# A change to a kernel

A Trainium2 kernel in Tile. Each change is traced through the code before it is run; then its result is given, and at the end why.

## The kernel

This version passes the check below.

~~~python
from collections import defaultdict
from contextlib import ExitStack
import concourse.bass as bass
import concourse.tile as tile
from concourse import mybir
from concourse.bass import ts
from concourse.masks import make_identity
from concourse._compat import with_exitstack
FP = mybir.dt.float32
FR = mybir.dt.float32r
AF = mybir.ActivationFunctionType
ALU = mybir.AluOpType
AX = mybir.AxisListType
EPS = 1e-5
BIG = 1e30
P = 128
T = 512
C = 512
DH = 16
H = C // DH
W = DH + 1
NB = T // P
NC = C // P
NG = H // 4
WIDTH = H * W + 32 - W + 1
STEPS = 6
MM = 1.0
TR = 0.15
M1 = 0.27
S_SETS = [[(3, 0, 512)], [(2, 0, 384), (0, 384, 128)], [(1, 0, 256)]]
ST_SETS = [[(0, 0, 512)], [(3, 0, 128), (1, 128, 384)], [(2, 0, 256)]]
class InOrder:
    def __init__(self, tc, engine):
        self.tc, self.engine = tc, engine
    def __getattr__(self, name):
        f = getattr(self.engine, name)
        def call(*args, **kwargs):
            return self.tc.keep_in_program_order(f(*args, **kwargs))
        return call
class Block:
    def __init__(self, tc, ctx, a):
        self.tc, self.a = tc, a
        nc = self.nc = tc.nc
        self.pe = InOrder(tc, nc.tensor)
        self.dve = InOrder(tc, nc.vector)
        self.act = InOrder(tc, nc.scalar)
        self.pool = InOrder(tc, nc.gpsimd)
        self.sp = InOrder(tc, nc.sync)
        self.B = a["x"].shape[0]
        self.F = a["wd"].shape[0]
        self.NF = self.F // P
        pool = lambda name, **k: ctx.enter_context(tc.tile_pool(name=name, **k))
        self.const = pool("const", bufs=1)
        self.work = pool("work", bufs=2)
        self.small = pool("small", bufs=5)
        self.dram = pool("dram", bufs=1, space=bass.MemoryType.DRAM)
        self.ps_s = pool("ps_s", bufs=1, space=bass.MemoryType.PSUM)
        self.ps_t = pool("ps_t", bufs=1, space=bass.MemoryType.PSUM)
        self.ps_av = pool("ps_av", bufs=1, space=bass.MemoryType.PSUM)
        self.ps_d = pool("ps_d", bufs=3, space=bass.MemoryType.PSUM)
        self.todo = defaultdict(list)
        self.step = 0
        self.exact = False
        for name in "xts xns xnts x1s x2ts kts qts nms pts avs ots ocs rcs wts hts wfs yas xrs pieces".split():
            setattr(self, name, {})
        self.constants()
    def tile(self, shape, tag, bufs=None, pool=None, dtype=FP):
        kw = {} if bufs is None else {"bufs": bufs}
        return (pool or self.work).tile(shape, dtype, tag=tag, name=tag, **kw)
    def psum(self, name):
        return self.ps_d.tile([P, 512], FP, tag="d", name=name)
    def later(self, steps, f, *args):
        self.todo[self.step + steps].append((f, args))
    def constants(self):
        nc, a, con = self.nc, self.a, self.const
        for tb in range(2):
            self.load_x(0, tb)
        self.load_w(0, "q")
        self.load_w(0, "k")
        self.ident = con.tile([P, P], FP, tag="ident", name="ident")
        make_identity(nc, self.ident)
        self.neghalf = con.tile([P, 1], FP, tag="neghalf", name="neghalf")
        nc.gpsimd.memset(self.neghalf, -0.5)
        self.row = {}
        for name in ("bv", "bo", "dscale"):
            self.row[name] = con.tile([P, C], FP, tag=name, name=name)
            nc.scalar.dma_start(out=self.row[name], in_=a[name].partition_broadcast(P))
        self.col = {}
        for name in ("bq", "bk", "gs", "us"):
            self.col[name] = con.tile(list(a[name].shape), FP, tag=name, name=name)
            nc.scalar.dma_start(out=self.col[name], in_=a[name])
        self.cos = con.tile([P, T], FP, tag="cos", name="cos")
        self.sin = con.tile([P, T], FP, tag="sin", name="sin")
        nc.scalar.dma_start(out=self.cos, in_=a["cos"])
        nc.scalar.dma_start(out=self.sin, in_=a["sin"])
        self.gh = con.tile([P, self.NF], FP, tag="gh", name="gh")
        self.gu = con.tile([P, self.NF], FP, tag="gu", name="gu")
        nc.vector.tensor_scalar_mul(self.gh, self.col["gs"], 0.5)
        nc.vector.tensor_tensor(self.gu, self.gh, self.col["us"], ALU.mult)
        self.mask = con.tile([P, 2 * P], FP, tag="mask", name="mask")
        nc.gpsimd.memset(self.mask, 0.0)
        for i in range(2):
            m = self.mask[:, ts(i, P)]
            nc.gpsimd.affine_select(
                out=m, in_=m, compare_op=ALU.is_ge, fill=-BIG, base=0, pattern=[[-1, P]], channel_multiplier=1
            )
        self.v17 = []
        for i in range(2):
            t = con.tile([P, NB, WIDTH], FP, tag=f"v17_{i}", name=f"v17_{i}")
            nc.gpsimd.memset(t, 0.0)
            nc.gpsimd.memset(t[:, :, DH : H * W : W], 1.0)
            self.v17.append(t)
        one = self.tile([16, T], "y", bufs=2)
        nc.vector.memset(one, 1.0)
        self.qd, self.kd, self.od, self.rd = [], [], [], []
        for par in range(2):
            for c in range(NC):
                q = self.dram.tile([9 * DH, T], FP, tag=f"qd{par}{c}", name="qd")
                k = self.dram.tile([8 * W + DH, T], FP, tag=f"kd{par}{c}", name="kd")
                nc.scalar.dma_start(out=q[8 * DH :, :], in_=one)
                nc.scalar.dma_start(out=k[0 : 8 * W, :].rearrange("(h w) t -> h w t", w=W)[:, DH, :], in_=one[0:8, :])
                nc.scalar.dma_start(out=k[8 * W :, :], in_=one)
                self.qd.append(q)
                self.kd.append(k)
                self.od.append(self.dram.tile([8 * 32, T], FP, tag=f"od{par}{c}", name="od"))
                self.rd.append(self.dram.tile([8, T], FP, tag=f"rd{par}{c}", name="rd"))
        self.wgs = self.dram.tile([self.NF, P, 2, NC, P], FP, tag="wgs", name="wgs")
        self.wds = self.dram.tile([self.F, C], FP, tag="wds", name="wds")
        self.wd = con.tile([P, self.NF, C], FR, tag="wd", name="wd")
        self.odd = con.tile([P, self.NF + (self.NF + 1) // 2], FP, tag="odd", name="odd")
        self.flag = con.tile([1, 1], mybir.dt.int32, tag="flag", name="flag")
        self.ones = con.tile([P, 1], FP, tag="ones", name="ones")
        nc.vector.memset(self.ones, 1.0)
    def check_weights(self):
        a = self.a
        def compare(i, w, r):
            junk = self.tile(list(w.shape), "pt", bufs=4)
            self.dve.scalar_tensor_tensor(
                junk, w, 1.0, r, ALU.mult, ALU.not_equal, accum_out=self.odd[:, i : i + 1]
            )
        def gate_up(f):
            w = self.tile([P, 2 * NC * P], "wf", bufs=3)
            self.sp.dma_start(out=w, in_=a["wgu"][f].rearrange("p w c j -> p (w c j)"))
            r = self.tile([P, 2 * NC * P], "pt", bufs=4, dtype=FR)
            self.act.copy(r, w)
            compare(f, w, r)
            self.later(1, lambda: self.sp.dma_start(out=self.wgs[f].rearrange("p w c j -> p (w c j)"), in_=r.bitcast(FP)))
        def down(i):
            k = min(2, self.NF - 2 * i)
            w = self.tile([P, 2, C], "wf", bufs=3)
            self.sp.dma_start(
                out=w[:, 0:k, :], in_=a["wd"][2 * i * P : (2 * i + k) * P, :].rearrange("(f p) c -> p f c", p=P)
            )
            r = self.wd[:, 2 * i : 2 * i + k, :]
            self.act.copy(r, w[:, 0:k, :])
            compare(self.NF + i, w[:, 0:k, :], r)
        def total():
            n = self.small.tile([P, 1], FP, tag="ln_ve", name="odd_sum")
            self.dve.reduce_sum(out=n, in_=self.odd, axis=AX.X)
            p = self.psum("pm")
            self.pe.matmul(p[0:1, 0:1], n, self.ones, start=True, stop=True)
            self.dve.tensor_copy(self.flag, p[0:1, 0:1])
        return (
            [lambda f=f: gate_up(f) for f in range(self.NF)]
            + [lambda i=i: down(i) for i in range((self.NF + 1) // 2)]
            + [total]
        )
    def load_x(self, b, tb):
        t = self.tile([P, C], "x", bufs=2)
        self.sp.dma_start(out=t, in_=self.a["x"][b, ts(tb, P), :])
        self.xts[b, tb] = t
    def load_w(self, b, name):
        t = self.tile([P, NC, C], "w", bufs=2)
        self.sp.dma_start(out=t, in_=self.a["w" + name].rearrange("(k p) n -> p k n", p=P))
        self.wts[b, name] = t
    def stats(self, src):
        st = self.small.tile([P, 6], FP, tag="ln_st", name="ln_st")
        mv = self.small.tile([P, 2], FP, tag="ln_mv", name="ln_mv")
        ve = self.small.tile([P, 1], FP, tag="ln_ve", name="ln_ve")
        rstd = self.small.tile([P, 1], FP, tag="ln_rstd", name="ln_rstd")
        self.dve.bn_stats(out=st, in_=src)
        self.dve.bn_aggr(out=mv, in_=st)
        self.dve.tensor_scalar_add(ve, mv[:, 1:2], EPS)
        self.pool.tensor_tensor(rstd, ve, self.neghalf, ALU.pow)
        return mv[:, 0:1], rstd
    def scaled(self, out, src, mr):
        self.dve.tensor_scalar(out, src, mr[0], mr[1], ALU.subtract, ALU.mult)
    def turn(self, tiles, key, tb, to, big):
        st = {}
        def go(c):
            if c == 0:
                st["p"] = self.psum("px")
            self.pe.transpose(st["p"][:, ts(c, P)], tiles[key, tb][:, ts(c, P)], self.ident)
            if c == NC - 1:
                del tiles[key, tb]
                p = st["p"].rearrange("p (c t) -> p c t", c=NC)
                if big == "xntf" and self.exact:
                    if tb == 0:
                        to[key] = [self.tile([P, NC, T], big + i, bufs=1, dtype=FR) for i in ("", "l")]
                    hi, lo = (t[:, :, ts(tb, P)] for t in to[key])
                    self.act.copy(hi, p)
                    self.dve.tensor_tensor(lo, p, hi, ALU.subtract)
                    return
                if tb == 0:
                    to[key] = self.tile([P, NC, T], big, bufs=1)
                self.act.copy(to[key][:, :, ts(tb, P)], p)
        return [(TR, lambda c=c: go(c)) for c in range(NC)]
    def product(self, name, n, lhs, rhs, tail, cost=MM):
        st = {}
        def go(i):
            if i == 0:
                st["p"] = self.psum(name)
            self.pe.matmul(st["p"], lhs(i), rhs(i), start=(i == 0), stop=(i == n - 1))
            if i == n - 1:
                tail(st["p"])
        return [(cost, lambda i=i: go(i)) for i in range(n)]
    def norm_1(self, b, tb):
        xt = self.xts.pop((b, tb))
        mr = self.stats(xt)
        def rest():
            xn = self.tile([P, C], "xn", bufs=3)
            self.scaled(xn, xt, mr)
            self.xns[("a", b), tb] = xn
            if tb + 2 < NB:
                self.load_x(b, tb + 2)
        return rest
    def v_block(self, b, tb):
        def tail(p):
            self.dve.tensor_tensor(
                self.v17[b % 2][:, tb, 0 : H * W].rearrange("p (h w) -> p h w", w=W)[:, :, 0:DH],
                p.rearrange("p (h d) -> p h d", d=DH),
                self.row["bv"].rearrange("p (h d) -> p h d", d=DH),
                ALU.add,
            )
        return self.product("pv", NC, lambda c: self.xnts["a", b][:, c, ts(tb, P)], lambda c: self.wts[b, "v"][:, c, :], tail)
    def qk_block(self, b, name, c):
        bias = self.col["b" + name]
        st = {}
        def tail(p):
            ya = st["a"] = self.tile([P, T], "ya", bufs=2)
            ys = st["s"] = self.tile([P, T], "ys", bufs=2)
            for h in range(2):
                i, o = slice(64 * h, 64 * h + 64), slice(64 - 64 * h, 128 - 64 * h)
                self.act.activation(ys[o, :], p[i, :], AF.Identity, bias=bias[i, c : c + 1])
            self.dve.scalar_tensor_tensor(ya, p, bias[:, c : c + 1], self.cos, ALU.add, ALU.mult)
            self.pool.tensor_tensor(ys, ys, self.sin, ALU.mult)
        def rest():
            ya, ys = st["a"], st["s"]
            self.dve.tensor_tensor(ya, ya, ys, ALU.add)
            d, w = (self.qd, DH) if name == "q" else (self.kd, W)
            d = d[(b % 2) * NC + c][0 : 8 * w, :].rearrange("(h w) t -> h w t", w=w)
            for h in range(2):
                self.sp.dma_start(out=d[:, 8 * h : 8 * h + 8, :], in_=ya[64 * h : 64 * h + 64, :])
        return self.product(
            "p" + name, NC, lambda i: self.wts[b, name][:, i, ts(c, P)], lambda i: self.xnts["a", b][:, i, :], tail
        ), rest
    def o_block(self, b, tb):
        st = {}
        def tail(p):
            x1 = st["x1"] = self.tile([P, C], "x1", bufs=4)
            self.dve.tensor_tensor(x1, p, self.row["bo"], ALU.add)
            st["mr"] = self.stats(x1)
        def rest_1():
            x1 = self.x1s[b, tb] = st["x1"]
            self.scaled(x1, x1, st["mr"])
            self.pool.tensor_tensor(x1, x1, self.xrs.pop((b, tb)), ALU.add)
        def rest_2():
            st["mr"] = self.stats(st["x1"])
        def rest_3():
            xn = self.tile([P, C], "xn", bufs=3)
            self.scaled(xn, st["x1"], st["mr"])
            self.xns[("f", b), tb] = xn
        return self.product(
            "po", NC, lambda c: self.ocs[b, c][:, ts(tb, P)], lambda c: self.wts[b, "o"][:, c, :], tail
        ), rest_1, rest_2, rest_3
    def load_xr(self, b, tb):
        t = self.tile([P, C], "xr", bufs=2)
        self.sp.dma_start(out=t, in_=self.a["x"][b, ts(tb, P), :])
        self.xrs[b, tb] = t
    def load_wf(self, b, f):
        if self.exact:
            t = self.tile([P, 2, NC, P], "wf", bufs=3, dtype=FR)
            self.sp.dma_start(out=t.bitcast(FP), in_=self.wgs[f])
        else:
            t = self.tile([P, 2, NC, P], "wf", bufs=3)
            self.sp.dma_start(out=t, in_=self.a["wgu"][f])
        self.wfs[b, f] = t
    def gate_up(self, b, f):
        st = {}
        def tail_g(p):
            st["g"] = p
            sg = st["sg"] = self.tile([P, T], "sg", bufs=2)
            self.act.activation(sg, p, AF.Tanh, scale=self.gh[:, f : f + 1])
            self.dve.scalar_tensor_tensor(sg, sg, 1.0, p, ALU.add, ALU.mult)
        def tail_u(p):
            if f == 0:
                self.hts[b] = self.tile([P, self.NF, T], "ht", bufs=1)
            self.dve.scalar_tensor_tensor(self.hts[b][:, f, :], p, self.gu[:, f : f + 1], st["sg"], ALU.mult, ALU.mult)
        if self.exact:
            x = lambda i: self.xnts["f", b][i % 2][:, i // 2, :]
            w = lambda k: (lambda i: self.wfs[b, f][:, k, i // 2, :])
            g = self.product("pg", 2 * NC, w(0), x, tail_g, M1)
            return g + self.product("pu", 2 * NC, w(1), x, tail_u, M1)
        x = lambda c: self.xnts["f", b][:, c, :]
        g = self.product("pg", NC, lambda c: self.wfs[b, f][:, 0, c, :], x, tail_g)
        u = self.product("pu", NC, lambda c: self.wfs[b, f][:, 1, c, :], x, tail_u)
        return g + u
    def down(self, b, tb):
        st = {}
        def tail(p):
            y = st["y"] = self.tile([P, C], "y", bufs=2)
            self.dve.tensor_tensor(y, p, self.row["dscale"], ALU.mult)
            st["mr"] = self.stats(y)
        def rest():
            y = st["y"]
            self.scaled(y, y, st["mr"])
            self.pool.tensor_tensor(y, y, self.x1s.pop((b, tb)), ALU.add)
        def store():
            self.sp.dma_start(out=self.a["out"][b, ts(tb, P), :], in_=st["y"])
        if self.exact:
            return self.product(
                "pd",
                2 * self.NF,
                lambda i: self.pieces[b, tb, i // 8][i % 2][:, i // 2 % 4, :],
                lambda i: self.wd[:, i // 2, :],
                tail,
                M1,
            ), rest, store
        return self.product(
            "pd", self.NF, lambda f: self.hts[b][:, f, ts(tb, P)], lambda f: self.wd[:, f, :], tail
        ), rest, store
    def split(self, b, tb, k):
        n = min(4, self.NF - 4 * k)
        h = self.hts[b][:, 4 * k : 4 * k + n, ts(tb, P)]
        hi, lo = (self.tile([P, 4, P], i, bufs=3, dtype=FR) for i in ("hh", "hl"))
        self.act.copy(hi[:, 0:n, :], h)
        self.pool.tensor_tensor(lo[:, 0:n, :], h, hi[:, 0:n, :], ALU.subtract)
        self.pieces[b, tb, k] = hi, lo
    @staticmethod
    def merge(items, f, after):
        items.append((-after, f))
    @staticmethod
    def laid(items):
        out, waiting = [], []
        for cost, f in items:
            if cost < 0:
                waiting.append([-cost, f])
                continue
            out.append((cost, f))
            if cost == 0:
                continue
            for w in waiting:
                w[0] -= 1
            for w in [w for w in waiting if w[0] <= 0]:
                out.append((0, w[1]))
                waiting.remove(w)
        return out + [(0, f) for _, f in waiting]
    def dense(self, b):
        L = []
        nxt, old = b + 1 < self.B, b >= 1
        o, bn = b - 1, b + 1
        do = lambda f, *args: L.append((0, lambda: f(*args)))
        if nxt:
            do(self.load_w, bn, "q")
            for tb in range(NB):
                L += self.v_block(bn, tb)
        else:
            L.append((28 * MM, lambda: None))
        if old:
            do(self.load_w, o, "o")
            do(self.load_xr, o, 0)
            do(self.load_xr, o, 1)
        if nxt:
            for c in range(NC):
                items, rest = self.qk_block(bn, "q", c)
                L += items
                self.merge(L, rest, 4)
            do(self.load_w, bn, "k")
        if old:
            do(self.load_wf, o, 0)
            do(self.load_wf, o, 1)
            for tb in range(NB):
                items, r1, r2, r3 = self.o_block(o, tb)
                L += items
                if tb >= 1 and tb + 1 < NB:
                    do(self.load_xr, o, tb + 1)
                for r, k in ((r1, 3), (r2, 6), (r3, 9)):
                    self.merge(L, r, k)
        for c in range(NC):
            if nxt:
                items, rest = self.qk_block(bn, "k", c)
                L += items
                self.merge(L, rest, 4)
            if old:
                L += self.turn(self.xns, ("f", o), c, self.xnts, "xntf")
        return L
    def load_group(self, n):
        b, g = divmod(n, NG)
        i, row = (b % 2) * NC + g // 2, 4 * (g % 2)
        for d, w, to, tag in ((self.kd, W, self.kts, "kt"), (self.qd, DH, self.qts, "qt")):
            d = d[i]
            t = self.tile([P, T], tag, bufs=4)
            src = d[row * w : row * w + 4 * w, :].rearrange("(j w) t -> j w t", w=w)
            src = bass.AP(tensor=src.tensor, offset=src.offset, ap=[[w * T, 4], [T, 32], [1, T]])
            self.sp.dma_start(out=t, in_=src)
            to[n] = t
    def scores(self, n, third, pair, m, third_m, pair_m):
        ps = pm = None
        todo = [[], []]
        if 0 <= n < self.B * NG:
            ps = self.ps_t.tile([P, 2, T], FP, tag="st", name="st")
            for jj in range(2):
                r = slice(32 * (2 * pair + jj), 32 * (2 * pair + jj) + W)
                for kb, at, w in ST_SETS[third]:
                    todo[0].append((ps[:, jj, at : at + w], self.kts[n][r, ts(kb, P)], self.qts[n][r, T - w : T]))
        if 0 <= m < self.B * NG:
            pm = self.ps_s.tile([P, 2, T], FP, tag="s", name="s")
            for jj in range(2):
                r = slice(32 * (2 * pair_m + jj), 32 * (2 * pair_m + jj) + DH)
                for qb, at, w in S_SETS[third_m]:
                    todo[1].append((pm[:, jj, at : at + w], self.qts[m][r, ts(qb, P)], self.kts[m][r, 0:w]))
        k = max(len(todo[0]), len(todo[1])) // 2
        for i in range(2):
            for t in todo:
                for jj in range(2):
                    per = len(t) // 2
                    if i < per:
                        out, l, r = t[jj * per + i]
                        self.pe.matmul(out, l, r, start=True, stop=True)
        if ps is not None:
            self.weights(n, third, pair, ps)
        if pm is not None:
            self.maxima(m, third_m, pair_m, pm)
    def maxima(self, m, third, pair, s):
        if m not in self.nms:
            self.nms[m] = self.tile([P, 4, NB], "nm", bufs=2)
        nm = self.nms[m]
        blocks = S_SETS[third]
        first = blocks[0][2] - P
        k = len(blocks)
        diag = s[:, :, first : first + k * P]
        mask = self.mask[:, 0 : k * P].unsqueeze(1).to_broadcast([P, 2, k * P])
        self.dve.tensor_tensor(diag, diag, mask, ALU.add)
        for qb, at, w in blocks:
            self.dve.tensor_reduce(
                out=nm[:, 2 * pair : 2 * pair + 2, qb], in_=s[:, :, at : at + w], axis=AX.X, op=ALU.max, negate=True
            )
    def turn_maxima(self, m):
        p = self.psum("pm")
        self.pe.transpose(p[0:16, 0:P], self.nms.pop(m).rearrange("p j b -> p (j b)"), self.ident)
        t = self.tile([16, P], "nmt", bufs=2)
        self.act.copy(t, p[0:16, 0:P])
        self.later(1, lambda: self.sp.dma_start(out=self.qts[m][DH : P : 32, :], in_=t))
    def weights(self, n, third, pair, ps):
        pt = self.tile([P, 2, T], "pt", bufs=4)
        w = sum(w for _, _, w in ST_SETS[third])
        self.act.activation(pt[:, :, :w], ps[:, :, :w], AF.Exp, scale=0.25)
        if len(ST_SETS[third]) == 2:
            d = pt[:, :, 0 : 2 * P]
            pat = [[0, 2], [0, 2], [1, P]]
        else:
            d = pt[:, :, 0:P]
            pat = [[0, 2], [1, P]]
        self.pool.affine_select(out=d, in_=d, compare_op=ALU.is_ge, fill=0.0, base=0, pattern=pat, channel_multiplier=-1)
        self.pts[n, third, pair] = pt
    def values(self, n, third):
        b, g = divmod(n, NG)
        if third == 0:
            self.avs[n] = self.ps_av.tile([P, T], FP, tag="av", name="av")
        av = self.avs[n]
        for kb, at, w in ST_SETS[third]:
            for j in range(4):
                h = 4 * g + j
                self.pe.matmul(
                    av[32 * j : 32 * j + 32, T - w : T],
                    self.v17[b % 2][:, kb, h * W : h * W + 32],
                    self.pts[n, third, j // 2][:, j % 2, at : at + w],
                    start=(kb == 0),
                    stop=(third == 2),
                )
        for pair in range(2):
            del self.pts[n, third, pair]
        if third == 2:
            del self.kts[n], self.qts[n]
            ot = self.tile([P, T], "ot", bufs=1)
            self.act.copy(ot, self.avs.pop(n))
            i = (b % 2) * NC + g // 2
            self.later(1, lambda: self.sp.dma_start(out=self.od[i][P * (g % 2) : P * (g % 2) + P, :], in_=ot))
            if g % 2:
                self.later(2, self.sums, b, g // 2)
    def sums(self, b, c):
        i = (b % 2) * NC + c
        od = self.od[i].rearrange("(h w) t -> h w t", w=32)
        s = self.tile([P, 32], "sum", bufs=2)
        self.sp.dma_start(out=s, in_=od[:, DH, :].rearrange("h (u t) -> h u t", t=32))
        oc = self.ocs[b, c] = self.tile([P, T], "oc", bufs=4)
        self.sp.dma_start(out=oc, in_=od[:, 0:DH, :])
        self.later(1, self.sums_2, b, c, s)
    def sums_2(self, b, c, s):
        i = (b % 2) * NC + c
        self.dve.reciprocal(s, s)
        self.sp.dma_start(out=self.rd[i].rearrange("h (u t) -> h u t", t=32), in_=s)
        rc = self.tile([P, T], "rc", bufs=1)
        self.sp.dma_start(out=rc, in_=self.rd[i].unsqueeze(1).to_broadcast([8, DH, T]))
        self.later(2, lambda: self.pool.tensor_tensor(self.ocs[b, c], self.ocs[b, c], rc, ALU.mult))
    def run_list(self, L, steps):
        L = self.laid(L)
        total = sum(c for c, _ in L)
        done, i = 0.0, 0
        for s in range(steps):
            goal = total * (s + 1) / steps
            while i < len(L) and (done + L[i][0] / 2 < goal or s == steps - 1):
                L[i][1]()
                done += L[i][0]
                i += 1
            yield
    def ffn_list(self, o, nxt2):
        L = []
        do = lambda f, *args: L.append((0, lambda: f(*args)))
        NK = (self.NF + 3) // 4
        for f in range(self.NF if o is not None else 0):
            if f + 2 < self.NF:
                do(self.load_wf, o, f + 2)
            L += self.gate_up(o, f)
            if self.exact and (f % 4 == 3 or f == self.NF - 1):
                do(self.split, o, 0, f // 4)
        if nxt2 is not None:
            for tb in range(2):
                do(self.load_x, nxt2, tb)
        for tb in range(NB):
            rests = []
            if nxt2 is not None:
                st = {}
                def first(tb=tb, st=st):
                    st["rest"] = self.norm_1(nxt2, tb)
                do(first)
                rest = lambda st=st: st["rest"]()
                if o is not None:
                    self.merge(L, rest, 4)
                else:
                    do(rest)
            if o is not None:
                items, rest, store = self.down(o, tb)
                if self.exact and tb + 1 < NB:
                    for k in range(NK):
                        L += items[8 * k : 8 * k + 8]
                        do(self.split, o, tb + 1, k)
                else:
                    L += items
                self.merge(L, rest, 4)
                self.merge(L, store, 8)
            if nxt2 is not None:
                if tb == NB - 1:
                    do(self.load_w, nxt2, "v")
                L += self.turn(self.xns, ("a", nxt2), tb, self.xnts, "xnta")
        return L
    def one_step(self, work, n, i):
        for f, args in self.todo.pop(self.step, []):
            f(*args)
        third, pair = divmod(i, 2)
        if i == 0 and n + 3 < self.B * NG and n >= -2:
            self.load_group(n + 3)
        if i == 1 and 0 <= n + 1 < self.B * NG:
            self.turn_maxima(n + 1)
        self.scores(n, third, pair, n + 2, third, 1 - pair)
        for t, at in ((0, 3), (1, 5), (2, 7)):
            k, j = divmod(at, STEPS)
            if j == i and 0 <= n - k < self.B * NG:
                self.values(n - k, t)
        next(work, None)
        self.step += 1
    def run(self):
        B = self.B
        for tb in range(NB):
            rest = self.norm_1(0, tb)
            rest()
            for _, f in self.turn(self.xns, ("a", 0), tb, self.xnts, "xnta"):
                f()
        checks = self.check_weights()
        for name in "qk":
            rests = []
            for c in range(NC):
                items, rest = self.qk_block(0, name, c)
                for _, f in items:
                    f()
                rests.append(rest)
                if len(rests) > 1:
                    rests.pop(0)()
                for _ in range(3):
                    if checks:
                        checks.pop(0)()
                        self.flush()
            rests.pop(0)()
            if name == "q":
                self.load_w(0, "v")
        for tb in range(NB):
            for _, f in self.v_block(0, tb):
                f()
        while checks:
            checks.pop(0)()
        self.flush()
        odd = self.nc.values_load(self.flag, min_val=0, max_val=1 << 22)
        kept = {k: v.copy() for k, v in vars(self).items() if isinstance(v, dict)}
        with self.tc.If(odd == 0) as arm:
            self.exact = True
            self.batches()
            self.flush()
        vars(self).update(kept)
        with arm.Else():
            self.exact = False
            self.step = 0
            self.sp.dma_start(out=self.wds, in_=self.a["wd"])
            self.wd = self.wd.bitcast(FP)
            self.sp.dma_start(out=self.wd, in_=self.wds.rearrange("(f p) c -> p f c", p=P))
            self.batches()
    def flush(self):
        for k in sorted(self.todo):
            for f, args in self.todo.pop(k):
                f(*args)
    def batches(self):
        B = self.B
        self.load_group(0)
        L = self.ffn_list(None, 1)
        work = self.run_list(L, 2 * STEPS)
        for n in (-2, -1):
            for i in range(STEPS):
                self.one_step(work, n, i)
        for b in range(B):
            L = self.dense(b)
            if b >= 1 or b + 2 < B:
                L += self.ffn_list(b - 1 if b >= 1 else None, b + 2 if b + 2 < B else None)
            work = self.run_list(L, NG * STEPS if b >= 1 else 36)
            for g in range(NG):
                for i in range(STEPS):
                    self.one_step(work, b * NG + g, i)
        o = B - 1
        L = []
        L.append((0, lambda: self.load_w(o, "o")))
        for tb in range(2):
            L.append((0, lambda tb=tb: self.load_xr(o, tb)))
        for f in range(2):
            L.append((0, lambda f=f: self.load_wf(o, f)))
        work = self.run_list(L, 1)
        for i in range(STEPS + 2):
            self.one_step(work, B * NG + i // STEPS, i % STEPS)
        rs = []
        for tb in range(NB):
            items, r1, r2, r3 = self.o_block(o, tb)
            for _, f in items:
                f()
            if tb >= 1 and tb + 1 < NB:
                self.load_xr(o, tb + 1)
            rs.append((r1, r2, r3))
            r1()
            if tb >= 1:
                rs[tb - 1][1]()
                rs[tb - 1][2]()
        rs[-1][1]()
        rs[-1][2]()
        for tb in range(NB):
            for _, f in self.turn(self.xns, ("f", o), tb, self.xnts, "xntf"):
                f()
        for _, f in self.laid(self.ffn_list(o, None)):
            f()
@with_exitstack
def kernel_body(ctx, tc, **a):
    Block(tc, ctx, a).run()
def rope_table(np):
    frame, gamma = 144, 0.5
    theta = np.float32(10000.0) ** (-np.arange(0, DH, 2, dtype=np.float32) / np.float32(DH))
    place = np.arange(T)
    temporal = np.floor((place // frame) * gamma)
    angle = sum((p.astype(np.float32)[:, None] * theta).astype(np.float64) for p in (place, temporal))
    cos = np.tile(np.cos(angle).T, (16, 1))
    sin = np.tile(np.sin(angle).T, (8, 1))
    return cos.astype(np.float32), np.concatenate([-sin, sin]).astype(np.float32)
def kernel(**inputs):
    import numpy as np
    import concourse.bacc as bacc
    from concourse.bass_utils import run_bass_kernel_spmd
    a = {k: np.asarray(v) for k, v in inputs.items()}
    x = a["L0_attn_hidden_states"]
    ins = {"x": x}
    order = np.arange(C).reshape(NC, 8, 2, DH // 2).transpose(0, 2, 1, 3).reshape(-1)
    for w in "qkvo":
        m, v = a[f"L0_attn_W{w}"].T, a[f"L0_attn_b{w}"]
        ins[f"w{w}"] = m[:, order] if w in "qk" else m
        ins[f"b{w}"] = v[order].reshape(NC, P).T if w in "qk" else v
    g, u = (a[f"L0_ffn_{n}_w"].reshape(-1, P, NC, P).transpose(0, 3, 2, 1) for n in ("gate", "up"))
    ins["wgu"] = np.stack([g, u], 2)
    ins["wd"] = a["L0_ffn_down_w"].T
    ins["gs"] = a["L0_ffn_gate_s"].reshape(-1, P).T
    ins["us"] = a["L0_ffn_up_s"].reshape(-1, P).T
    ins["dscale"] = a["L0_ffn_down_s"]
    ins["cos"], ins["sin"] = rope_table(np)
    nc = bacc.Bacc("TRN2", target_bir_lowering=False, num_devices=1, dynamic_dma_scratch_size=1024)
    arrays, args = {}, {}
    for name, v in ins.items():
        v = np.ascontiguousarray(v)
        arrays[f"in_{name}"] = v
        args[name] = nc.dram_tensor(f"in_{name}", v.shape, mybir.dt.from_np(v.dtype), kind="ExternalInput").ap()
    out = nc.dram_tensor("out_0", x.shape, FP, kind="ExternalOutput").ap()
    with tile.TileContext(nc) as tc:
        kernel_body(tc, **args, out=out)
    r = run_bass_kernel_spmd(nc, [arrays], core_ids=[0])
    return r.results[0]["out_0"]
~~~

## The check

Each version is built for the chip and then run in the instruction-level simulator with its race detector on. The run must end, and the outputs must be finite and agree with the reference within bounds. A version can fail by a data race, a semaphore race, a deadlock, NaN or inf, wrong values, a read of memory that it has not written, or a refusal by the build. The simulator fills memory that was never written with NaN and refuses most reads of bytes that still belong to an earlier tile. Tile gives a tile its slot at its first write; tiles of one tag take their slots in the order in which the code first writes them, while other ready work may be reordered; a deadlock over slots is found when the kernel is built. The race detector takes semaphore waits and drains, with what follows from them, as order. Queue order serves between TensorE's matmuls and transposes, except in the row-tile case below; on another engine it does not order a compute instruction's write after an earlier compute instruction's read, whatever the distance. It also counts as data races, when nothing orders them, two engines on one PSUM bank and 32-partition quadrant, reads included; two matmuls from different row tiles of one tiling mode into one bank and quadrant; and two Pool instructions in which different Q7 cores both read or both write the same 16 partitions, the cores being counted from each operand's start partition. A wait on an engine's compute instruction covers its earlier compute instructions. Most reads of SBUF or PSUM bytes last written under another tensor's name are refused, padding included.

## Change 1, to the kernel above

~~~diff
--- before.py
+++ after.py
@@ -27,7 +27,8 @@
 MM = 1.0
 TR = 0.15
 M1 = 0.27
-S_SETS = [[(3, 0, 512)], [(2, 0, 384), (0, 384, 128)], [(1, 0, 256)]]
+S_SETS = [[(3, 0, 512)], [(0, 384, 128), (2, 0, 384)], [(1, 0, 256)]]
+S_DIAG = [(384, 512), (256, 512), (128, 256)]
 ST_SETS = [[(0, 0, 512)], [(3, 0, 128), (1, 128, 384)], [(2, 0, 256)]]
 class InOrder:
     def __init__(self, tc, engine):
@@ -61,7 +62,7 @@
         self.todo = defaultdict(list)
         self.step = 0
         self.exact = False
-        for name in "xts xns xnts x1s x2ts kts qts nms pts avs ots ocs rcs wts hts wfs yas xrs pieces".split():
+        for name in "xts xns xnts x1s x2ts ks qs mxs nms pts avs ots ocs rcs wts hts wfs yas xrs pieces".split():
             setattr(self, name, {})
         self.constants()
     def tile(self, shape, tag, bufs=None, pool=None, dtype=FP):
@@ -110,18 +111,13 @@
             nc.gpsimd.memset(t, 0.0)
             nc.gpsimd.memset(t[:, :, DH : H * W : W], 1.0)
             self.v17.append(t)
-        one = self.tile([16, T], "y", bufs=2)
-        nc.vector.memset(one, 1.0)
+        self.one = con.tile([P, P], FR, tag="one", name="one")
+        nc.vector.memset(self.one.bitcast(FP), 1.0)
         self.qd, self.kd, self.od, self.rd = [], [], [], []
         for par in range(2):
             for c in range(NC):
-                q = self.dram.tile([9 * DH, T], FP, tag=f"qd{par}{c}", name="qd")
-                k = self.dram.tile([8 * W + DH, T], FP, tag=f"kd{par}{c}", name="kd")
-                nc.scalar.dma_start(out=q[8 * DH :, :], in_=one)
-                nc.scalar.dma_start(out=k[0 : 8 * W, :].rearrange("(h w) t -> h w t", w=W)[:, DH, :], in_=one[0:8, :])
-                nc.scalar.dma_start(out=k[8 * W :, :], in_=one)
-                self.qd.append(q)
-                self.kd.append(k)
+                self.qd.append(self.dram.tile([8 * 32, T], FP, tag=f"qd{par}{c}", name="qd"))
+                self.kd.append(self.dram.tile([8 * 32, T], FP, tag=f"kd{par}{c}", name="kd"))
                 self.od.append(self.dram.tile([8 * 32, T], FP, tag=f"od{par}{c}", name="od"))
                 self.rd.append(self.dram.tile([8, T], FP, tag=f"rd{par}{c}", name="rd"))
         self.wgs = self.dram.tile([self.NF, P, 2, NC, P], FP, tag="wgs", name="wgs")
@@ -218,7 +214,7 @@
         xt = self.xts.pop((b, tb))
         mr = self.stats(xt)
         def rest():
-            xn = self.tile([P, C], "xn", bufs=3)
+            xn = self.tile([P, C], "xn", bufs=2)
             self.scaled(xn, xt, mr)
             self.xns[("a", b), tb] = xn
             if tb + 2 < NB:
@@ -237,8 +233,8 @@
         bias = self.col["b" + name]
         st = {}
         def tail(p):
-            ya = st["a"] = self.tile([P, T], "ya", bufs=2)
-            ys = st["s"] = self.tile([P, T], "ys", bufs=2)
+            ya = st["a"] = self.tile([P, T], "ya", bufs=1)
+            ys = st["s"] = self.tile([P, T], "ys", bufs=1)
             for h in range(2):
                 i, o = slice(64 * h, 64 * h + 64), slice(64 - 64 * h, 128 - 64 * h)
                 self.act.activation(ys[o, :], p[i, :], AF.Identity, bias=bias[i, c : c + 1])
@@ -247,13 +243,18 @@
         def rest():
             ya, ys = st["a"], st["s"]
             self.dve.tensor_tensor(ya, ya, ys, ALU.add)
-            d, w = (self.qd, DH) if name == "q" else (self.kd, W)
-            d = d[(b % 2) * NC + c][0 : 8 * w, :].rearrange("(h w) t -> h w t", w=w)
-            for h in range(2):
-                self.sp.dma_start(out=d[:, 8 * h : 8 * h + 8, :], in_=ya[64 * h : 64 * h + 64, :])
+            hi, lo = st["y"] = [self.tile([P, T], n, bufs=1, dtype=FR) for n in ("yh", "yl")]
+            self.act.copy(hi, ya)
+            self.pool.tensor_tensor(lo, ya, hi, ALU.subtract)
+        def store():
+            d = (self.qd if name == "q" else self.kd)[(b % 2) * NC + c].rearrange("(h w) t -> h w t", w=32)
+            for i, y in enumerate(st["y"]):
+                for h in range(2):
+                    r = 16 * i + 8 * h
+                    self.sp.dma_start(out=d[:, r : r + 8, :], in_=y[64 * h : 64 * h + 64, :].bitcast(FP))
         return self.product(
             "p" + name, NC, lambda i: self.wts[b, name][:, i, ts(c, P)], lambda i: self.xnts["a", b][:, i, :], tail
-        ), rest
+        ), rest, store
     def o_block(self, b, tb):
         st = {}
         def tail(p):
@@ -267,7 +268,7 @@
         def rest_2():
             st["mr"] = self.stats(st["x1"])
         def rest_3():
-            xn = self.tile([P, C], "xn", bufs=3)
+            xn = self.tile([P, C], "xn", bufs=2)
             self.scaled(xn, st["x1"], st["mr"])
             self.xns[("f", b), tb] = xn
         return self.product(
@@ -332,7 +333,7 @@
     def split(self, b, tb, k):
         n = min(4, self.NF - 4 * k)
         h = self.hts[b][:, 4 * k : 4 * k + n, ts(tb, P)]
-        hi, lo = (self.tile([P, 4, P], i, bufs=3, dtype=FR) for i in ("hh", "hl"))
+        hi, lo = (self.tile([P, 4, P], i, bufs=2, dtype=FR) for i in ("hh", "hl"))
         self.act.copy(hi[:, 0:n, :], h)
         self.pool.tensor_tensor(lo[:, 0:n, :], h, hi[:, 0:n, :], ALU.subtract)
         self.pieces[b, tb, k] = hi, lo
@@ -357,6 +358,7 @@
         return out + [(0, f) for _, f in waiting]
     def dense(self, b):
         L = []
+        normed = []
         nxt, old = b + 1 < self.B, b >= 1
         o, bn = b - 1, b + 1
         do = lambda f, *args: L.append((0, lambda: f(*args)))
@@ -372,9 +374,10 @@
             do(self.load_xr, o, 1)
         if nxt:
             for c in range(NC):
-                items, rest = self.qk_block(bn, "q", c)
+                items, rest, store = self.qk_block(bn, "q", c)
                 L += items
-                self.merge(L, rest, 4)
+                self.merge(L, rest, 3)
+                self.merge(L, store, 5)
             do(self.load_w, bn, "k")
         if old:
             do(self.load_wf, o, 0)
@@ -384,62 +387,77 @@
                 L += items
                 if tb >= 1 and tb + 1 < NB:
                     do(self.load_xr, o, tb + 1)
+                normed.append(r3)
                 for r, k in ((r1, 3), (r2, 6), (r3, 9)):
-                    self.merge(L, r, k)
+                    if r is not r3 or tb < 2:
+                        self.merge(L, r, k)
         for c in range(NC):
             if nxt:
-                items, rest = self.qk_block(bn, "k", c)
+                items, rest, store = self.qk_block(bn, "k", c)
                 L += items
-                self.merge(L, rest, 4)
-            if old:
-                L += self.turn(self.xns, ("f", o), c, self.xnts, "xntf")
+                self.merge(L, rest, 3)
+                self.merge(L, store, 5)
+            for tb in ([], [0], [1], [2, 3])[c] if old else ():
+                L += self.turn(self.xns, ("f", o), tb, self.xnts, "xntf")
+                if tb + 2 < NB:
+                    do(normed[tb + 2])
         return L
     def load_group(self, n):
         b, g = divmod(n, NG)
-        i, row = (b % 2) * NC + g // 2, 4 * (g % 2)
-        for d, w, to, tag in ((self.kd, W, self.kts, "kt"), (self.qd, DH, self.qts, "qt")):
-            d = d[i]
-            t = self.tile([P, T], tag, bufs=4)
-            src = d[row * w : row * w + 4 * w, :].rearrange("(j w) t -> j w t", w=w)
-            src = bass.AP(tensor=src.tensor, offset=src.offset, ap=[[w * T, 4], [T, 32], [1, T]])
-            self.sp.dma_start(out=t, in_=src)
-            to[n] = t
-    def scores(self, n, third, pair, m, third_m, pair_m):
+        i, rows = (b % 2) * NC + g // 2, slice(P * (g % 2), P * (g % 2) + P)
+        q = self.tile([P, T], "q2", bufs=3, dtype=FR)
+        self.sp.dma_start(out=q.bitcast(FP), in_=self.qd[i][rows, :])
+        k = self.kd[i][rows, :].rearrange("(j i r) t -> j i (r t)", i=2, r=DH)
+        ks = []
+        for part, tag in enumerate(("kh", "kl")):
+            t = self.tile([P, T], tag, bufs=3, dtype=FR)
+            self.sp.dma_start(out=t.bitcast(FP), in_=k[:, part : part + 1, :].to_broadcast([4, 2, DH * T]))
+            ks.append(t)
+        self.qs[n], self.ks[n] = q, ks
+    def scores(self, n, m, third, pair):
         ps = pm = None
-        todo = [[], []]
+        todo = []
         if 0 <= n < self.B * NG:
             ps = self.ps_t.tile([P, 2, T], FP, tag="st", name="st")
+            q, ks, mx = self.qs[n], self.ks[n], self.mxs[n]
             for jj in range(2):
-                r = slice(32 * (2 * pair + jj), 32 * (2 * pair + jj) + W)
+                j = 32 * (2 * pair + jj)
+                r, r2 = slice(j, j + 32), slice(j, j + 2)
+                todo.append([])
                 for kb, at, w in ST_SETS[third]:
-                    todo[0].append((ps[:, jj, at : at + w], self.kts[n][r, ts(kb, P)], self.qts[n][r, T - w : T]))
+                    out, x = ps[:, jj, at : at + w], q[r, T - w : T]
+                    todo[-1] += [
+                        (out, ks[0][r, ts(kb, P)], x, True, False),
+                        (out, ks[1][r, ts(kb, P)], x, False, False),
+                        (out, self.one[r2, :], mx[r2, T - w : T], False, True),
+                    ]
         if 0 <= m < self.B * NG:
             pm = self.ps_s.tile([P, 2, T], FP, tag="s", name="s")
+            q, ks = self.qs[m], self.ks[m]
             for jj in range(2):
-                r = slice(32 * (2 * pair_m + jj), 32 * (2 * pair_m + jj) + DH)
-                for qb, at, w in S_SETS[third_m]:
-                    todo[1].append((pm[:, jj, at : at + w], self.qts[m][r, ts(qb, P)], self.kts[m][r, 0:w]))
-        k = max(len(todo[0]), len(todo[1])) // 2
-        for i in range(2):
+                j = 32 * (2 * (1 - pair) + jj)
+                r = slice(j, j + 32)
+                todo.append([])
+                for qb, at, w in S_SETS[third]:
+                    out, x = pm[:, jj, at : at + w], q[r, ts(qb, P)]
+                    todo[-1] += [(out, x, ks[0][r, 0:w], True, False), (out, x, ks[1][r, 0:w], False, True)]
+        for i in range(max((len(t) for t in todo), default=0)):
             for t in todo:
-                for jj in range(2):
-                    per = len(t) // 2
-                    if i < per:
-                        out, l, r = t[jj * per + i]
-                        self.pe.matmul(out, l, r, start=True, stop=True)
+                if i < len(t):
+                    out, l, r, first, last = t[i]
+                    self.pe.matmul(out, l, r, start=first, stop=last)
         if ps is not None:
             self.weights(n, third, pair, ps)
         if pm is not None:
-            self.maxima(m, third_m, pair_m, pm)
+            self.maxima(m, third, 1 - pair, pm)
     def maxima(self, m, third, pair, s):
         if m not in self.nms:
             self.nms[m] = self.tile([P, 4, NB], "nm", bufs=2)
         nm = self.nms[m]
         blocks = S_SETS[third]
-        first = blocks[0][2] - P
-        k = len(blocks)
-        diag = s[:, :, first : first + k * P]
-        mask = self.mask[:, 0 : k * P].unsqueeze(1).to_broadcast([P, 2, k * P])
+        first, last = S_DIAG[third]
+        diag = s[:, :, first:last]
+        mask = self.mask[:, 0 : last - first].unsqueeze(1).to_broadcast([P, 2, last - first])
         self.dve.tensor_tensor(diag, diag, mask, ALU.add)
         for qb, at, w in blocks:
             self.dve.tensor_reduce(
@@ -448,9 +466,14 @@
     def turn_maxima(self, m):
         p = self.psum("pm")
         self.pe.transpose(p[0:16, 0:P], self.nms.pop(m).rearrange("p j b -> p (j b)"), self.ident)
-        t = self.tile([16, P], "nmt", bufs=2)
-        self.act.copy(t, p[0:16, 0:P])
-        self.later(1, lambda: self.sp.dma_start(out=self.qts[m][DH : P : 32, :], in_=t))
+        hi, lo = [self.tile([16, P], i, bufs=1, dtype=FR) for i in ("nmh", "nml")]
+        self.act.copy(hi, p[0:16, 0:P])
+        self.dve.tensor_tensor(lo, p[0:16, 0:P], hi, ALU.subtract)
+        mx = self.mxs[m] = self.tile([P, T], "mx", bufs=2, dtype=FR)
+        def put():
+            for i, t in enumerate((hi, lo)):
+                self.sp.dma_start(out=mx[i:P:32, :].bitcast(FP), in_=t.bitcast(FP))
+        self.later(1, put)
     def weights(self, n, third, pair, ps):
         pt = self.tile([P, 2, T], "pt", bufs=4)
         w = sum(w for _, _, w in ST_SETS[third])
@@ -481,7 +504,7 @@
         for pair in range(2):
             del self.pts[n, third, pair]
         if third == 2:
-            del self.kts[n], self.qts[n]
+            del self.ks[n], self.qs[n], self.mxs[n]
             ot = self.tile([P, T], "ot", bufs=1)
             self.act.copy(ot, self.avs.pop(n))
             i = (b % 2) * NC + g // 2
@@ -500,7 +523,7 @@
         i = (b % 2) * NC + c
         self.dve.reciprocal(s, s)
         self.sp.dma_start(out=self.rd[i].rearrange("h (u t) -> h u t", t=32), in_=s)
-        rc = self.tile([P, T], "rc", bufs=1)
+        rc = self.tile([P, T], "xr", bufs=2)
         self.sp.dma_start(out=rc, in_=self.rd[i].unsqueeze(1).to_broadcast([8, DH, T]))
         self.later(2, lambda: self.pool.tensor_tensor(self.ocs[b, c], self.ocs[b, c], rc, ALU.mult))
     def run_list(self, L, steps):
@@ -558,11 +581,11 @@
         for f, args in self.todo.pop(self.step, []):
             f(*args)
         third, pair = divmod(i, 2)
-        if i == 0 and n + 3 < self.B * NG and n >= -2:
-            self.load_group(n + 3)
-        if i == 1 and 0 <= n + 1 < self.B * NG:
+        if i == 0 and n + 2 < self.B * NG:
+            self.load_group(n + 2)
+        self.scores(n, n + 2 if third >= 1 else n + 1, third, pair)
+        if i == 2 and 0 <= n + 1 < self.B * NG:
             self.turn_maxima(n + 1)
-        self.scores(n, third, pair, n + 2, third, 1 - pair)
         for t, at in ((0, 3), (1, 5), (2, 7)):
             k, j = divmod(at, STEPS)
             if j == i and 0 <= n - k < self.B * NG:
@@ -580,17 +603,19 @@
         for name in "qk":
             rests = []
             for c in range(NC):
-                items, rest = self.qk_block(0, name, c)
-                for _, f in items:
+                items, rest, store = self.qk_block(0, name, c)
+                for _, f in items[:-1]:
                     f()
-                rests.append(rest)
-                if len(rests) > 1:
-                    rests.pop(0)()
+                for f in rests:
+                    f()
+                items[-1][1]()
+                rests = [rest, store]
                 for _ in range(3):
                     if checks:
                         checks.pop(0)()
                         self.flush()
-            rests.pop(0)()
+            for f in rests:
+                f()
             if name == "q":
                 self.load_w(0, "v")
         for tb in range(NB):
@@ -613,13 +638,15 @@
             self.wd = self.wd.bitcast(FP)
             self.sp.dma_start(out=self.wd, in_=self.wds.rearrange("(f p) c -> p f c", p=P))
             self.batches()
+    def turn_all(self, o, tb):
+        for _, f in self.turn(self.xns, ("f", o), tb, self.xnts, "xntf"):
+            f()
     def flush(self):
         for k in sorted(self.todo):
             for f, args in self.todo.pop(k):
                 f(*args)
     def batches(self):
         B = self.B
-        self.load_group(0)
         L = self.ffn_list(None, 1)
         work = self.run_list(L, 2 * STEPS)
         for n in (-2, -1):
@@ -650,16 +677,17 @@
                 f()
             if tb >= 1 and tb + 1 < NB:
                 self.load_xr(o, tb + 1)
-            rs.append((r1, r2, r3))
+            rs.append((r2, r3))
             r1()
             if tb >= 1:
-                rs[tb - 1][1]()
-                rs[tb - 1][2]()
-        rs[-1][1]()
-        rs[-1][2]()
-        for tb in range(NB):
-            for _, f in self.turn(self.xns, ("f", o), tb, self.xnts, "xntf"):
-                f()
+                for f in rs[tb - 1]:
+                    f()
+            if tb >= 2:
+                self.turn_all(o, tb - 2)
+        for f in rs[-1]:
+            f()
+        for tb in (2, 3):
+            self.turn_all(o, tb)
         for _, f in self.laid(self.ffn_list(o, None)):
             f()
 @with_exitstack
~~~

### Trace

**Step 1. Hunks in order.**
- `S_SETS[1]` reversed and `S_DIAG` added: columns of the `s` PSUM tile and its diagonal.
- Dicts `kts qts` become `ks qs mxs`.
- `one` becomes a const [128,128] FR tile. `qd`/`kd` become [256,512] DRAM, and their constant rows go.
- `xn` 3→2 buffers, `ya`/`ys` 2→1, new `yh`/`yl` (1 each). `qk_block` gains `store`.
- `hh`/`hl` 3→2.
- `dense`: merge distances 3 and 5; `r3` of tb 2, 3 moved behind turns 0, 1.
- `load_group`: `q2`, `kh`, `kl`, 3 buffers each. `scores`: hi/lo accumulation plus `one`×`mx`. `turn_maxima`: `nmh`, `nml`, `mx`.
- `sums_2`: `rc` moves from tag "rc" (1) to tag "xr" (2).
- `one_step`, `run`, `batches`: schedule of groups, tail of the o blocks, `turn_all`.

**Step 2. Columns of S.** Third 1 now holds block 0 at 384..512 and block 2 at 0..384. The diagonals are 384..512 and 256..384, and `S_DIAG[1]` is (256, 512). Third 0 gives 384..512, and third 2 (block 1, width 256) gives 128..256. All three agree.

**Step 3. Do hi and lo multiply out?** `store` puts hi in rows 0..15 of each head's 32 and lo in 16..31. `kh` repeats the hi half twice and `kl` the lo half, through `to_broadcast([4, 2, DH * T])`: 4·2·8192 = 128·512 elements. So `q2`·`kh` + `q2`·`kl` covers all four products. `mx` rows 32j and 32j+1 get hi and lo of the negated maximum from `mx[i:P:32, :]`, and only `r2` (those two rows) is read. No unwritten row is read.

**Step 4. PSUM groups.** Each `jj` has its own 2 KiB bank. A block's three matmuls run start, middle, stop before the next block's start clears the bank's bits. Per the Trainium skill's PSUM page such a clear leaves the data, and the first block is already complete. K=32 and K=2 at partition 32j lie in the same row tile, so queue order serves.

**Step 5. Group schedule.** Group m is loaded at n=m−2, i=0. S thirds 1, 2 follow at i=2..5, third 0 at n=m−1, i=0,1, `turn_maxima` at i=2, put at i=3, and S^T starts at n=m. For m=0: load at n=−2, thirds 1, 2 there, third 0 at n=−1. At n=m+1 the load of m+3 needs the slot of m, last read at n=m, i=5. Three buffers suffice, and two suffice for `mx`.

**Step 6. `ya`, `ys`, `yh`, `yl`.** `rest` comes after 3 items, and the next tail is the 4th item, so `ya` is read first. `store` is at 5 and the next `rest` at 7. In `run` the rests run before `items[-1]`. Ordered.

**Step 7. `xn` with 2.** In `dense` r3 of tb 0, 1 fill both slots; turn 0, then `normed[2]`; turn 1, then `normed[3]`. Without k items, rest_2 of tb 2 fires at item 18 and of tb 3 at 22, before items 20 and 24 end those turns. In the tail, turn 0 precedes r3 of tb 3 and follows r3 of tb 1, and r3 of tb 2 comes after turn 0. Closed by `self.turn_all(o, tb - 2)`.

**Step 8. `hh`/`hl` with 2.** If the number of pieces per tb is 3, a split's ACT copy waits for eight later matmuls. A cycle would need those to lie beyond two `scores` calls. `NF` is not printed; for `NF` = 11, a step carries about 2.45 to 2.9 of cost, while eight items cost 2.16 (2.76 with a turn between). The eight fall within one step boundary, and `scores` of the next step needs only `weights` issued before the copy. This does not close a cycle for that size.

**Step 9. Space.** In KiB the change is `one` +0.5, `xn` −2, `ya`/`ys` −4, `yh`/`yl` +4, `hh`/`hl` −4, `kt`/`qt` −16, `q2`/`kh`/`kl` +18, `mx` +4, `nmt` to `nmh`/`nml` 0, `rc` −2: in all −1.5. It fits where the old version did.

**Step 10. `rc` among the `xr` slots, inside the batches.** Does `rc` meet two held `xr` tiles there? For batch o, chunk 3, `sums_2` falls in step 4 of the next batch. `load_xr(o, 0)` and `(o, 1)` come after 16 units of v work (about step 5 at 2.9 per step), or after the 28-unit filler in the last batch. So `rc` takes a slot first, its multiply at step 6 releases it, and `xr` 1 merely waits. Later `rc` tiles wait at most for an o block of the previous batch, which does not need them.

**Step 11. The same in the tail of `batches`.** There `L` holds `load_w`, then `self.load_xr(o, tb)` for tb 0, 1, and `work = self.run_list(L, 1)`. With one step, `s == steps - 1` at once, so all of `L` is issued in the first `one_step`, i=0. Both "xr" slots are then taken by x rows of the last batch.

The last group's `values(n-1, 2)` runs at n=B·NG, i=1. Then `later(2, self.sums, ...)` gives i=3, and `sums_2` gives i=4. There `rc = self.tile([P, T], "xr", bufs=2)` is first written by a DMA: the third tile of its tag, with both slots held. Its multiply is queued for i=6.

**Step 12. Who releases a slot?** `xr` 0 is last read in `rest_1` of `o_block(o, 0)`: `self.pool.tensor_tensor(x1, x1, self.xrs.pop((b, tb)), ALU.add)`. That needs `x1` from the `po` product, whose four matmuls read `self.ocs[b, c]` for c = 0..3. `ocs[o, 3]` is final only after `self.pool.tensor_tensor(self.ocs[b, c], self.ocs[b, c], rc, ALU.mult)`, which reads `rc`. So `rc` waits for `xr` 0, `xr` 0 for `po`, `po` for the multiply, and the multiply for `rc`. `xr` 1 is the same with tb 1, whose product also reads `ocs[o, 3]`. Earlier `rc` tiles are already released (chunk 2's multiply is at i=0 of the last group), so none lends a slot. The old "rc" tag had its own buffer, so no such edge existed.

**Step 13. Weighing.** The cycle depends on neither timing nor unseen sizes: the tag order `xr` 0, `xr` 1, `rc` is fixed, and every edge is a data dependency. It is in both arms of the `If`, since both call `batches`. The other places closed; the remaining uncertainty is a builder objection to an FR operand or DMA shape, which the printed lines do not show. The forecast is a slot deadlock found at the build.

Verdict before the run: it deadlocks (chance of passing: 4 in 100).

### Result

The version deadlocked.

~~~text
DeadlockException: Deadlock detected!
Tile xr_34635 (needed by I-34636, InstDMACopy from kernel.py::39) is waiting for a slot of tag 'xr' (without tag= or offset=, a tile's tag is its name) of pool 'work' (bufs=2); all of that tag's slots are held by xr_34614, xr_34616.
If the tiles on a line above must be live at the same time, raise bufs= for their tag or give some of them another tag.
  line 731, in kernel: with tile.TileContext(nc) as tc:
~~~

## Trying a fix

Steps 11 and 12 found it. `xr_34635`, first written by I-34636, fits the `rc` of `sums_2`; holders `xr_34614` and `xr_34616` fit the two tail `load_xr` tiles. One repair is to take `rc` off tag "xr"; the single "ot" slot is idle then and costs no space.

~~~diff
--- before.py
+++ after.py
@@ -524,5 +524,5 @@
         self.dve.reciprocal(s, s)
         self.sp.dma_start(out=self.rd[i].rearrange("h (u t) -> h u t", t=32), in_=s)
-        rc = self.tile([P, T], "xr", bufs=2)
+        rc = self.tile([P, T], "ot", bufs=1)
         self.sp.dma_start(out=rc, in_=self.rd[i].unsqueeze(1).to_broadcast([8, DH, T]))
         self.later(2, lambda: self.pool.tensor_tensor(self.ocs[b, c], self.ocs[b, c], rc, ALU.mult))
~~~

`ot` is written at i=1 and stored at i=2; `rc` takes the slot at i=4, and its multiply at the next i=0 precedes the next `ot`. Both are [P, T], so space is unchanged. It also covers the `Else` arm, where four steps at NF = 11 may reach `load_xr` before `rc`. The new edge, the next `ot` copy waiting for the multiply, looks looser than existing waits on `oc`. A hidden fault remains the main risk. Chance of passing: 79 in 100.

The patched version was refused by the build.

~~~text
ValueError: Unable to balance aps with more than 3 dims for APs kh_554 and kd_132 with shapes [128, 1, 1, 512] and [4, 2, 16, 512]; aps [[512, 128], [1, 1], [1, 1], [1, 512]] and [[16384, 4], [0, 2], [512, 16], [1, 512]]
  Generated at kernel.py:39
  line 731, in kernel: with tile.TileContext(nc) as tc:
~~~

### A second try, on top of the first

The first fault is gone: no slot message remains, and the build now refuses a fault the deadlock hid. In `load_group`, `kh` is one DMA from `to_broadcast([4, 2, DH * T])`. The destination has 128 partitions of 512 elements, so the source's run of 8192 is split into 16 rows of 512. That makes [4, 2, 16, 512], with steps 16384, 0, 512 and 1: four dimensions where three are allowed. The step 0 cannot merge with its neighbours. Change 1 brought this line in, and `kl` uses it too. A repair must remove one dimension. One DMA per head j does so: 32 consecutive partitions against [2, 16, 512]. Slicing by copy instead would step partitions inside the SBUF side. The printed `rc` and `oc` loads already have three dimensions.

~~~diff
--- before.py
+++ after.py
@@ -412,5 +412,7 @@
         for part, tag in enumerate(("kh", "kl")):
             t = self.tile([P, T], tag, bufs=3, dtype=FR)
-            self.sp.dma_start(out=t.bitcast(FP), in_=k[:, part : part + 1, :].to_broadcast([4, 2, DH * T]))
+            for j in range(4):
+                r = slice(32 * j, 32 * j + 32)
+                self.sp.dma_start(out=t[r, :].bitcast(FP), in_=k[j, part : part + 1, :].to_broadcast([2, DH * T]))
             ks.append(t)
         self.qs[n], self.ks[n] = q, ks
~~~

Each head's source becomes [[0, 2], [512, 16], [1, 512]], three dimensions like the `rc` load, and four DMAs fill partitions 0 to 127 of `kh` and of `kl` with the same values. Space and slots stay as they were. Eight K loads per group replace two, so more waits hang on these tiles. The other new DMAs match older shapes. The main risk is a later fault that this refusal hid, for instance over an FR operand such as `one`. Chance of passing: 74 in 100.

The patched version passed the check.

The run confirms both repairs together: the build accepts the slot order and the K loads, and the values agree with the reference; the patched version was not run on a chip. It cures both faults and keeps the hi/lo scores and the space saving. What it gives up is one K load per part and an "ot" copy free of the multiply by `rc`. No run tested the `Else` case of "xr" alone.

## Why change 1 failed

Two rules decide. Slots of a tag go in first-write order, by the statement of the check, so a tile must not wait for a holder whose release depends on it. The separate "rc" buffer protected these lines before the change. By the second message, a DMA may need at most three dimensions once both sides are matched. The old K load, with steps w·T, T and 1, had three.

On a chip. The build stops while the instructions are being ordered, so no program exists and nothing reaches a chip.

The trace in hindsight. Steps 11 and 12 decided the first fault. Step 10 is false as a general closure: "about step 5 at 2.9 per step" holds only for the exact arm. With `exact` False and the same NF = 11, a middle batch costs 66.4 + 132 + 2.4 = 200.8 over 48 steps, about 4.18 each; four steps reach 16.73, past the 16 units of v work. The loads then issue at i=3, before `sums_2` at i=4, and the same cycle threatens (not run; it needs B of at least 3, and at B = 3 the middle batch lacks the last 2.4, so it costs 198.4 and four steps reach 16.53, still past 16). Step 13's "The other places closed" falls with it. The patched version removes this case, since `rc` no longer shares the "xr" slots.

Step 3 counted the elements of the K load, 4·2·8192 = 128·512, but not its dimensions. Step 13 did name "DMA shape" as a remaining doubt, and the second refusal was one; its doubt about an FR operand did not come true. Steps 8 and 10 rested on an assumed NF, which is not printed.

To carry over. When a tile is moved into the tag of another, list the first writes of that tag in every phase and branch, and check that no holder's release depends on the newcomer; recompute the schedule for each arm's own costs. For a new DMA, count the dimensions after both sides are matched, not only the elements.
